# A change to a kernel

A Trainium2 kernel in raw Bass. Each change is traced through the code before it is run; then its result is given, and at the end why.

## The inputs

The reference program's inputs, by name, type and shape:

~~~text
x: float32 [32, 64, 256]
ctx_512: float32 [32, 1601, 128]
L0_xattn_Wq: float32 [256, 256]
L0_xattn_bq: float32 [256]
L0_xattn_Wk: float32 [128, 256]
L0_xattn_bk: float32 [256]
L0_xattn_Wv: float32 [128, 256]
L0_xattn_bv: float32 [256]
L0_xattn_Wo: float32 [256, 256]
L0_xattn_bo: float32 [256]
L0_attn_w_qkv: float32 [256, 768]
L0_ffn_gate_w: float32 [8, 256]
L0_ffn_rms_w: float32 [256]
L0_ffn_W1: float32 [8, 704, 256]
L0_ffn_W2: float32 [8, 704, 256]
L0_ffn_W3: float32 [8, 256, 704]
L1_xattn_Wq: float32 [256, 256]
L1_xattn_Wkv: float32 [512, 128]
L1_xattn_Wo: float32 [256, 256]
L1_attn_W_in: float32 [1024, 256]
L1_attn_W_out: float32 [256, 512]
L1_attn_conv_w_fwd: float32 [512, 4]
L1_attn_conv_b_fwd: float32 [512]
L1_attn_Wx_fwd: float32 [96, 512]
L1_attn_Wdt_fwd: float32 [512, 64]
L1_attn_bdt_fwd: float32 [512]
L1_attn_A_log_fwd: float32 [512, 16]
L1_attn_D_fwd: float32 [512]
L1_attn_conv_w_rev: float32 [512, 4]
L1_attn_conv_b_rev: float32 [512]
L1_attn_Wx_rev: float32 [96, 512]
L1_attn_Wdt_rev: float32 [512, 64]
L1_attn_bdt_rev: float32 [512]
L1_attn_A_log_rev: float32 [512, 16]
L1_attn_D_rev: float32 [512]
L1_ffn_wi_w: float32 [1024, 256]
L1_ffn_wo_w: float32 [256, 1024]
L1_ffn_lora_As: float32 [8, 16, 256]
L1_ffn_lora_Bs: float32 [8, 1024, 16]
L1_ffn_top_k_indices: int32 [2]
L1_ffn_top_k_values: float32 [2]
~~~

## The kernel

This version passes the check below. Parts that the changes do not touch are left out, as marked.

~~~python
import concourse.bass as bass
from concourse import mybir
from concourse.alu_op_type import AluOpType as ALU
from contextlib import ExitStack
F32 = mybir.dt.float32
F32R = mybir.dt.float32r
U32 = mybir.dt.uint32
I32 = mybir.dt.int32
ACT = mybir.ActivationFunctionType
AX = mybir.AxisListType
ds = bass.ds
P = 128
B, LQ, D = 32, 64, 256
LKV, DC = 1601, 128
H, DH = 16, 16
TOK = B * LQ
NT = TOK // P
KD = D // P
NB = 512
NBLK = TOK // NB
TPB = NB // P
# ... lines 22 to 25 left out
NE, DE = 8, 704
# ... lines 27 to 33 left out
DI, NS, KC, R = 512, 16, 4, 64
CI = DI // P
# ... lines 36 to 39 left out
    def sb(name, shape, dt=F32):
        return ctx.enter_context(nc.sbuf_tensor(name, shape, dt))
    def ps(name, shape, dt=F32):
        return ctx.enter_context(nc.psum_tensor(name, shape, dt))
    def sem(name):
        s = ctx.enter_context(nc.semaphore(name))
        sem.taken.append(s)
        return s
    sem.taken = []
# ... lines 49 to 61 left out
def layer_norm(nc, tag, x_sb, xnT, ident, rms=None, rows=None, loads=None):
    UT = 4
    with ExitStack() as ctx:
        sb, ps, sem = alloc(nc, ctx)
# ... lines 66 to 178 left out
    sb, ps, sem = alloc(nc, ctx)
# ... lines 180 to 199 left out
        for n, (c, blk) in enumerate(parts):
# ... lines 201 to 209 left out
        for n, (c, blk) in enumerate(parts):
# ... lines 211 to 213 left out
def cross_attention(nc, tag, x_sb, ident, x_sel, pair_mask, ctxT, wq, wk, wv, wo, bq, bv, bo):
# ... lines 215 to 254 left out
    ORDER = PROLOGUE + [op for s in range(STEPS) for op in step_ops(s)] + [("P", STEPS - 1), ("S", B - 1), ("W", B // 2 - 1)]
    AT = {op: n for n, op in enumerate(ORDER)}
    READS = {"act": 0, "dve": 0}
    READ = []
# ... lines 259 to 262 left out
    with ExitStack() as ctx:
        sb, ps, sem = alloc(nc, ctx)
# ... lines 265 to 334 left out
        bias = sb(f"{tag}_bias", [P, D])
# ... lines 336 to 338 left out
        const_done = sem(f"{tag}_const_done")
# ... lines 340 to 343 left out
        act_free = sem(f"{tag}_act_free")
        dve_free = sem(f"{tag}_dve_free")
        max_done = sem(f"{tag}_max_done")
        score_ready = [sem(f"{tag}_score_ready{ph}") for ph in range(2)]
        exp_done = sem(f"{tag}_exp_done")
# ... lines 349 to 352 left out
        def bank(op):
            return misc_ps[:, AT[op] % NMB, :]
        def last_maximum(b, n):
            return max((("M", b, n, j) for j in range(QUADS)), key=lambda op: AT[op])
        def made(e, op):
            e.wait_ge(misc_ready, AT[op] + 1)
        def read_out(e, op):
            reader, n = READ[AT[op]]
            e.wait_ge(act_free if reader == "act" else dve_free, n)
# ... lines 362 to 369 left out
        def _(pe):
            def open_bank(op):
                if AT[op] >= NMB:
                    read_out(pe, ORDER[AT[op] - NMB])
                return bank(op)
# ... lines 375 to 418 left out
            def spread_sums(op):
                b = op[1]
                dst = open_bank(op)
# ... lines 422 to 424 left out
            def project_out(op):
                dst = open_bank(op)
# ... lines 427 to 431 left out
            def weigh(op):
                s = op[1]
                g = s % NG
                dst = open_bank(op)
# ... lines 436 to 438 left out
                for h, i in enumerate(mine):
                    for r in range(GROUPS):
                        c, half = r // 2, r % 2
# ... lines 442 to 448 left out
            def scores(s):
# ... lines 450 to 463 left out
                def score(n, strips):
                    h, c = parts[n]
                    for j in strips:
                        rows = slice(j * 32, (j + 1) * 32)
# ... lines 468 to 526 left out
        def _(act):
# ... lines 528 to 536 left out
            def keep_values(op):
                g = op[1] % NG
                rows, n = slice(0, keys(tiles(g)[0])), len(tiles(g))
# ... lines 540 to 550 left out
            for s in range(STEPS):
                u, g = divmod(s, NG)
                rows, n = slice(0, keys(tiles(g)[0])), len(tiles(g)) * 2 * P
# ... lines 554 to 606 left out
        def _(dve):
# ... lines 608 to 626 left out
            HALF = GROUPS * LQ // 2
            def invert(op, half):
                read_out(dve, op)
                of = slice(half * HALF, (half + 1) * HALF)
# ... lines 631 to 639 left out
            def gather(op):
                b, g = divmod(op[1], NG)
                total = u_sb[:, b % 2, :, :].rearrange("p r q -> p (r q)")
                made(dve, op)
                if g == 0:
                    nc.vector.tensor_copy(total, bank(op)[:, 0:GROUPS * LQ]).then_inc(dve_free, 1)
                else:
                    read_out(dve, ("P", op[1] - 1))
                    nc.vector.tensor_tensor(total, bank(op)[:, 0:GROUPS * LQ], total, ALU.add).then_inc(dve_free, 1)
# ... lines 649 to 686 left out
def self_attention(nc, x_sb, ident, a):
    QUADS = 4
    HEAD_PAIRS = D // (2 * DH)
    HALF = HEAD_PAIRS // 2
    VB = 3
    with ExitStack() as ctx:
        sb, ps, sem = alloc(nc, ctx)
# ... lines 694 to 733 left out
        x_done = sem("s_x_done")
        block = open_block(nc, ctx, sem)
        FOLDS = 3
        def tokens(t):
            return slice(t * P, (t + 1) * P)
# ... lines 739 to 745 left out
        def _(pool):
            def add_up(t):
                pool.wait_ge(probs_done, t + 1)
                if t > 0:
                    pool.wait_ge(sums_done, t)
                w = probs[:, t % 2, :, :, :].rearrange("p n s k -> p (n s) k")
                nc.gpsimd.tensor_tensor(folded[:, :, 0:32], w[:, :, 0:32], w[:, :, 32:64], ALU.add).then_inc(fold_done, 1)
                pool.wait_ge(fold_done, FOLDS * t + 1)
                nc.gpsimd.tensor_tensor(folded[:, :, 0:16], folded[:, :, 0:16], folded[:, :, 16:32], ALU.add
                                        ).then_inc(fold_done, 1)
                pool.wait_ge(fold_done, FOLDS * t + 2)
                nc.gpsimd.tensor_tensor(folded[:, :, 0:8], folded[:, :, 0:8], folded[:, :, 8:16], ALU.add
                                        ).then_inc(fold_done, 1)
# ... lines 759 to 770 left out
        def _(pe):
            def project(t):
                if t > 0:
                    pe.wait_ge(kept, t)
                for c in range(2 * KD):
                    for k in range(KD):
                        ins = nc.tensor.matmul(qk_ps[:, c, :], w_sb[:, k, c * P:(c + 1) * P], xnT[:, k, tokens(t)],
                                               start=k == 0, stop=k == KD - 1)
                ins.then_inc(qk_done, 1)
                if t > 0:
                    pe.wait_ge(v_done, t)
                for k in range(KD):
                    ins = nc.tensor.matmul(value_ps[:, 0:D], xnT[:, k, tokens(t)], w_sb[:, k, 2 * D:3 * D],
                                           start=k == 0, stop=k == KD - 1)
                ins.then_inc(value_done, 1)
            def scores(t):
# ... lines 787 to 789 left out
                for c in range(KD):
                    for s in range(2):
                        for j in range(QUADS):
                            rows = slice(j * 32, (j + 1) * 32)
# ... lines 794 to 798 left out
            def turn(t):
                pe.wait_ge(probs_done, t + 1)
                for half in range(2):
                    if t + half > 0:
                        pe.wait_ge(pT_done, 2 * t + half)
                    for i in range(HALF):
                        ins = nc.tensor.transpose(
                            pT_ps[:, i, :], probs[:, t % 2, half * HALF + i, :, :].rearrange("p s k -> p (s k)"),
                            ident[:, :])
                    ins.then_inc(trans_done, 1)
# ... lines 809 to 834 left out
        def _(act):
            def keep(t):
# ... lines 837 to 839 left out
                for h in range(2):
                    nc.scalar.activation(qz[:, t % 2, :, h, :],
                                         qk_ps[:, 0:KD, :].rearrange("p c (s q) -> p (c s) q", q=LQ), ACT.Copy,
                                         scale=mask[:, h:h + 1])
# ... lines 844 to 876 left out
        def _(dve):
# ... lines 878 to 889 left out
            def divide(t):
# ... lines 891 to 901 left out
                for s in range(2):
                    for h in range(2):
                        own = rows_of(h)
# ... lines 905 to 918 left out
        sb, ps, sem = alloc(nc, ctx)
# ... lines 920 to 940 left out
        sb, ps, inner_sem = alloc(nc, ctx)
# ... lines 942 to 969 left out
def route(nc, ctx, x_sb, ident, a, w1, w2, w3, rms_w, prob, slot, block_expert, slot_rows,
          rms_in, w_in, zeroed, zero_out, scattered):
    sb, ps, sem = alloc(nc, ctx)
    xnT = normed(nc, ctx, "m")
    rows = sb("m_rows", [P, NT, D])
# ... lines 975 to 1006 left out
    first = sb("m_first", [P, NT, NE])
# ... lines 1008 to 1014 left out
    before = sb("m_before", [P, NE, NT])
# ... lines 1016 to 1119 left out
def expert_blocks(nc, ctx, ident, w1, w2, w3, rms_w, block_expert, slot_rows, slot_out, w_in, scattered, stored):
    sb, ps, sem = alloc(nc, ctx)
    HN = DE // 2
    rows = sb("m_block_rows", [P, 2, D])
    yT = sb("m_yT", [P, 2, KD, P])
    gate = sb("m_gate", [P, 2, HN])
# ... lines 1126 to 1134 left out
    rows_turned = sem("m_rows_turned")
# ... lines 1136 to 1142 left out
    out_done = sem("m_out_done")
# ... lines 1144 to 1147 left out
    def steps(engine, step):
# ... lines 1149 to 1158 left out
    def _(sp):
# ... lines 1160 to 1162 left out
        def step(pair, j, b):
            n = pair * 2 + j
            if exists(b, 2):
                sp.wait_ge(rows_turned, n + 1)
                load(pair * 2 + 2, j)
            sp.wait_ge(out_done, n + 1)
            sp.dma_start(slot_out.rearrange("(b p) d -> b p d", p=P)[ds(n, 1), :, :].rearrange("b p d -> p (b d)"),
                         out[:, j, :]).then_inc(stored[j], 16)
# ... lines 1171 to 1174 left out
    def _(pe):
        def turn_rows(pair, j):
            n = pair * 2 + j
            pe.wait_ge(rows_in[j], pair * 16 + 16)
            pe.wait_ge(yT_done, n)
            for c in range(KD):
                ins = nc.tensor.transpose(yT_ps[:, c * P:(c + 1) * P], rows[:, j, c * P:(c + 1) * P], ident[:, :])
            ins.then_inc(rows_turned, 1)
# ... lines 1183 to 1195 left out
        def step(pair, j, b):
            n = pair * 2 + j
            pe.wait_ge(h_done, n + 1)
            pe.wait_ge(hT_done, n * 2)
            for c in range(EC):
                m = ELAST if c == EC - 1 else P
                ins = nc.tensor.transpose(hT_ps[0:m, c // CB, c % CB * P:(c % CB + 1) * P],
                                          h[:, :, :].rearrange("p a n -> p (a n)")[:, c * P:c * P + m], ident[:, :])
                if c in (CB - 1, EC - 1):
                    ins.then_inc(h_turned, 1)
            if exists(b, 1):
                products(pair + (1 if j else 0), 1 - j)
            if exists(b, 2):
                turn_rows(pair + 1, j)
            e = pe.value_load(block_expert[0:1, ds(n, 1)], min_val=0, max_val=NE - 1)
            pe.wait_ge(hT_done, n * 2 + 2)
            pe.wait_ge(out_done, n)
            for c in range(EC):
                m = ELAST if c == EC - 1 else P
                ins = nc.tensor.matmul(out_ps[:, 0:D], hT[0:m, c, :],
                                       w3[0:m, ds(e, 1), c, :].rearrange("p e n -> p (e n)"),
                                       start=c == 0, stop=c == EC - 1)
            ins.then_inc(out_made, 1)
# ... lines 1219 to 1224 left out
    def _(act):
        def take_rows(n, j):
            act.wait_ge(rows_turned, n + 1)
            for c in range(KD):
                ins = nc.scalar.activation(yT[:, j, c, :], yT_ps[:, c * P:(c + 1) * P], ACT.Copy, scale=rms_w[:, c:c + 1])
            ins.then_inc(yT_done, 1)
        def silu(n):
            act.wait_ge(up_done, n + 1)
            act.wait_ge(h_done, n)
            nc.scalar.activation(gate[:, :, :], up_ps[:, :, 0:HN], ACT.Silu).then_inc(gate_done, 1)
        def step(pair, j, b):
            n = pair * 2 + j
            act.wait_ge(h_turned, n * 2 + 1)
            act.wait_ge(out_made, n)
            nc.scalar.activation(hT[:, 0:CB, :].rearrange("p c n -> p (c n)"), hT_ps[:, 0, :], ACT.Copy
                                 ).then_inc(hT_done, 1)
            if exists(b, 1):
                silu(n + 1)
            if exists(b, 2):
                take_rows(n + 2, j)
# ... lines 1245 to 1247 left out
        steps(act, step)
    @block.vector
    def _(dve):
        def hidden(n):
            dve.wait_ge(gate_done, n + 1)
            dve.wait_ge(h_turned, n * 2)
            nc.vector.tensor_tensor(h[:, :, :], mul_ps[:, :, 0:HN], gate[:, :, :], ALU.mult).then_inc(h_done, 1)
        def step(pair, j, b):
            n = pair * 2 + j
            dve.wait_ge(h_turned, n * 2 + 2)
            dve.wait_ge(out_made, n)
            nc.vector.tensor_copy(hT[:, CB, :], hT_ps[:, 1, 0:P])
            nc.vector.tensor_copy(hT[0:ELAST, CB + 1, :], hT_ps[0:ELAST, 1, P:2 * P]).then_inc(hT_done, 1)
            if exists(b, 1):
                hidden(n + 1)
            dve.wait_ge(out_made, n + 1)
            if b is None or b > 1:
                dve.wait_ge(stored[j], pair * 16)
            nc.vector.tensor_copy(out[:, j, :], out_ps[:, 0:D]).then_inc(out_done, 1)
        hidden(0)
        steps(dve, step)
def mamba(nc, x_sb, ident, a):
    with ExitStack() as ctx:
        sb, _, outer_sem = alloc(nc, ctx)
# ... lines 1272 to 1289 stand in the diff
    with ExitStack() as ctx:
# ... lines 1291 to 1296 stand in the diff
            sp.dma_start(win[:, :, :], a["b_win"]).then_inc(w_in, 16)
            sp.dma_start(wout[:, :, :], a["b_wout"]).then_inc(dir_in, 16)
            for d, tag in enumerate("fr"):
                sp.dma_start(wx[:, d, :, :], a[f"b{tag}_wx"]).then_inc(dir_in, 16)
                sp.dma_start(wdt[:, d, :], a[f"b{tag}_wdt"]).then_inc(dir_in, 16)
                sp.dma_start(vecs[:, d, :, :], a[f"b{tag}_vecs"]).then_inc(dir_in, 16)
                sp.dma_start(a_log[:, d, :, :], a[f"b{tag}_a_log"]).then_inc(dir_in, 16)
        layer_norm(nc, "ln_b", x_sb, xnT, ident, loads=loads)
        x_ps = ps("b_x_ps", [P, 2, NB])
        z_ps = ps("b_z_ps", [P, 2, NB])
        dbl_ps = ps("b_dbl_ps", [ROWS, 2, NB])
        zeroed = sem("b_zeroed")
        x_done = sem("b_x_done")
# ... lines 1310 to 1319 left out
        def _(sp):
            with sp.Fori(0, NBLK) as blk:
                for d in range(2):
                    tokens = ds(blk * NB, NB)
                    sp.wait_ge(rows_done, blk * 2 + d + 3)
                    sp.dma_start(b_rows[d, :, tokens], xdbl[R:R + NS, d, tokens]).then_inc(rows_out, 16)
            sp.wait_ge(rows_out, NBLK * 2 * 16)
        @block.tensor
        def _(pe):
            pe.wait_ge(w_in, 16)
            pe.wait_ge(dir_in, 16 * DIR_LOADS)
            pe.sem_inc(x_moved, 2)
            pe.sem_inc(z_moved, 2)
            pe.sem_inc(rows_done, 2)
# ... lines 1334 to 1356 left out
        def _(act):
            act.wait_ge(zeroed, 1)
            def silu(blk, c):
                for d in range(2):
                    act.wait_ge(conv_step, blk * (CI * 2 * KC) + (c * 2 * KC + 2 * (KC - 1) + d + 1))
                    t = xc[:, d, c, ds(blk * NB, NB)]
                    nc.scalar.activation(t, t, ACT.Silu).then_inc(xc_done, 1)
            def take_rows(blk):
                for d in range(2):
                    act.wait_ge(dbl_done, blk * 2 + d + 1)
                    nc.scalar.activation(xdbl[:, d, ds(blk * NB, NB)], dbl_ps[:, d, :], ACT.Copy).then_inc(rows_done, 1)
            def input_block(blk, first=False):
                for c in range(CI):
                    act.wait_ge(x_done, blk * CI + (c + 1))
                    if not first or c > 1:
                        act.wait_ge(conv_step, blk * (CI * 2 * KC) + (c - 1) * 2 * KC)
                    nc.scalar.activation(xpad[:, c % 2, :, KC - 1:KC - 1 + LQ], by_sequence(x_ps[:, c % 2, :]), ACT.Copy
                                         ).then_inc(x_moved, 1)
                    act.wait_ge(z_done, blk * CI + (c + 1))
                    nc.scalar.activation(zs[:, c, ds(blk * NB, NB)], z_ps[:, c % 2, :], ACT.Silu).then_inc(z_moved, 1)
                    if c > 0:
                        silu(blk, c - 1)
                    elif not first:
                        silu(blk - 1, CI - 1)
                    if c == CI - 1 and not first:
                        take_rows(blk - 1)
            input_block(0, first=True)
            with act.Fori(1, NBLK) as blk:
                input_block(blk)
            silu(NBLK - 1, CI - 1)
            take_rows(NBLK - 1)
        @block.vector
        def _(dve):
            nc.vector.memset(xpad[:, :, :, 0:KC - 1], 0.0)
            nc.vector.memset(xpad[:, :, :, KC - 1 + LQ:], 0.0).then_inc(zeroed, 1)
            def convolve(blk, c):
                dve.wait_ge(x_moved, blk * CI + (c + 3))
                for tap in range(KC):
                    for d in range(2):
                        out = by_sequence(xc[:, d, c, ds(blk * NB, NB)])
                        off = KC - 1 - tap + KC - 1 if d else tap
                        window = xpad[:, c % 2, :, off:off + LQ]
                        if tap == 0:
                            ins = nc.vector.tensor_scalar(out, window, vecs[:, d, c, 0:1], vecs[:, d, c, KC:KC + 1],
                                                          ALU.mult, ALU.add)
                        else:
                            dve.wait_ge(conv_step, blk * (CI * 2 * KC) + (c * 2 * KC + 2 * (tap - 1) + d + 1))
                            ins = nc.vector.scalar_tensor_tensor(out, window, vecs[:, d, c, tap:tap + 1], out,
                                                                 ALU.mult, ALU.add)
                        ins.then_inc(conv_step, 1)
            dve.wait_ge(dir_in, 16 * DIR_LOADS)
            for c in range(CI):
                convolve(0, c)
            with dve.Fori(1, NBLK) as blk:
                for c in range(CI):
                    convolve(blk, c)
# ... lines 1413 to 1431 stand in the diff
    decay_ps = ps("b_decay_ps", [P, 2, NB])
    a_done = sem("b_a_done")
# ... lines 1434 to 1458 stand in the diff
        return p // NBLK, p % NBLK
    def inside(p):
# ... lines 1461 to 1615 stand in the diff
            for c in range(CI):
                ins = nc.vector.tensor_scalar(diag[:, d, c, :], ident[:, :], vecs[:, d, c, KC + 2:KC + 3], None, ALU.mult)
# ... lines 1618 to 1686 stand in the diff
        sb, ps, sem = alloc(nc, ctx)
        xnT = normed(nc, ctx, "f")
        wi = sb("f_wi", [P, KD, FF])
        wo = sb("f_wo", [P, CF, D])
        wk = sb("f_wk", [P, TOPK, KD, FF])
        lora_a = sb("f_lora_a", [RANK, TOPK, D])
        lora_b = sb("f_lora_b", [RANK, TOPK, FF])
        index = sb("f_index", [1, TOPK], I32)
        value = sb("f_value", [P, TOPK])
        i_in = sem("f_i_in")
        w_in = sem("f_w_in")
        lora_in = sem("f_lora_in")
        def loads(sp):
            sp.dma_start(index[:, :], a["f_index"]).then_inc(i_in, 16)
# ... lines 1701 to 1704 left out
            for k in range(TOPK):
                e = sp.value_load(index[0:1, k:k + 1], min_val=0, max_val=NE - 1)
# ... lines 1707 to 1710 left out
        layer_norm(nc, "ln_f", x_sb, xnT, ident, loads=loads)
# ... lines 1712 to 1724 left out
        out_ps = ps("f_out_ps", [P, TPB, NB])
# ... lines 1726 to 1740 left out
        x_done = sem("f_x_done")
# ... lines 1742 to 1744 left out
        def part(blk):
            return slice(blk * NB, (blk + 1) * NB)
        @block.tensor
        def _(pe):
            for free, n in ((h0_done, 2), (h1_done, 2), (h_done, 2), (h_lo_done, 2), (h_used, CF), (x_done, TPB)):
                pe.sem_inc(free, n)
# ... lines 1751 to 1757 left out
            with pe.Fori(0, NBLK) as blk:
# ... lines 1759 to 1770 left out
                pe.wait_ge(x_done, blk * TPB + TPB)
                for c in range(CF):
                    pe.wait_ge(h_lo_done, blk * CF + c + 3)
                    for i in range(TPB):
                        rows = slice(i * P, (i + 1) * P)
# ... lines 1776 to 1780 left out
        def _(act):
            def split_x(blk):
                nc.scalar.activation(x_hi[:, :, part(blk)], xnT[:, :, part(blk)], ACT.Copy).then_inc(x_hi_done, 1)
            split_x(0)
            for n, (k, c, cols) in enumerate(LORA):
                act.wait_ge(wk_done, n + 1)
                nc.scalar.activation(wk_hi[:, k, c, cols], wk[:, k, c, cols], ACT.Copy).then_inc(wk_hi_done, 1)
            act.wait_ge(w_in, 48)
            nc.scalar.activation(wo_hi[:, :, :], wo[:, :, :], ACT.Copy).then_inc(wo_hi_done, 1)
# ... lines 1790 to 1804 left out
        def _(dve):
# ... lines 1806 to 1832 left out
            with dve.Fori(0, NBLK) as blk:
# ... lines 1834 to 1847 left out
                for i in range(TPB):
                    x_t = x_sb[:, ds(blk * TPB + i, 1), :].rearrange("p a d -> p (a d)")
                    nc.vector.tensor_tensor(x_t, out_ps[:, i, 0:D], x_t, ALU.add).then_inc(x_done, 1)
def program(nc, a, out):
    with ExitStack() as ctx:
        sb, ps, sem = alloc(nc, ctx)
        x_sb = sb("x", [P, NT, D])
        ident = sb("ident", [P, P])
# ... lines 1856 to 1947 left out
~~~

## The check

Each version is built for the chip and then run in the instruction-level simulator with its race detector on. The run must end, and the outputs must be finite and agree with the reference within bounds. A version can fail by a data race, a semaphore race, a deadlock, NaN or inf, wrong values, a read of memory that it has not written, or a refusal by the build. The simulator fills memory that was never written with NaN and refuses most reads of bytes that still belong to an earlier tile.

## Change 1, to the kernel above

~~~diff
--- before.py
+++ after.py
@@ -1272,18 +1272,17 @@
         zs = sb("b_zs", [P, CI, TOK])
         xc = sb("b_xc", [P, 2, CI, TOK])
         xdbl = sb("b_xdbl", [R + 2 * NS, 2, TOK])
-        wx = sb("b_wx", [P, 2, CI, R + 2 * NS])
         wdt = sb("b_wdt", [R, 2, DI])
         wout = sb("b_wout", [P, CI, D])
         vecs = sb("b_vecs", [P, 2, CI, KC + 3])
         a_log = sb("b_a_log", [P, 2, CI, NS])
         b_rows = nc.dram_tensor("b_b_rows", (2, NS, TOK), F32, kind="Internal").ap()
         dir_in = outer_sem("b_dir_in")
-        project(nc, x_sb, ident, a, zs, xc, xdbl, wx, wdt, wout, vecs, a_log, b_rows, dir_in)
+        project(nc, x_sb, ident, a, zs, xc, xdbl, wdt, wout, vecs, a_log, b_rows, dir_in)
         recur(nc, ctx, outer_sem, x_sb, ident, zs, xc, xdbl, wdt, wout, vecs, a_log, b_rows)
 def by_sequence(ap):
     return ap.rearrange("p (s l) -> p s l", l=LQ)
-def project(nc, x_sb, ident, a, zs, xc, xdbl, wx, wdt, wout, vecs, a_log, b_rows, dir_in):
+def project(nc, x_sb, ident, a, zs, xc, xdbl, wdt, wout, vecs, a_log, b_rows, dir_in):
     SEQ = NB // LQ
     DIR_LOADS = 9
     ROWS = R + 2 * NS
@@ -1291,6 +1290,7 @@
         sb, ps, sem = alloc(nc, ctx)
         xnT = normed(nc, ctx, "b")
         win = sb("b_win", [P, KD, 2 * DI])
+        wx = sb("b_wx", [P, 2, CI, R + 2 * NS])
         xpad = sb("b_xpad", [P, 2, SEQ, PADL])
         w_in = sem("b_win_in")
         def loads(sp):
@@ -1413,19 +1413,22 @@
 def recur(nc, ctx, outer_sem, x_sb, ident, zs, xc, xdbl, wdt, wout, vecs, a_log, b_rows):
     sb, ps, sem = alloc(nc, ctx)
     PASSES = 2 * NBLK
-    TPH = TPB // 2
-    BY_ACT = TPB - 1
-    PARTS = NS * BY_ACT + 1
-    a_neg = sb("b_a_neg", [P, 2, CI, NS])
+    STATES = PASSES * NS
+    FIRST = 2
+    CAP = 80.0
+    TURNED = (1, 0, 3, 2)
+    READ = (0, 3, 2)
+    SUMMED = 1
+    OH = D // 2
+    a_neg = a_log
     diag = sb("b_diag", [P, 2, CI, P])
-    table = sb("b_table", [P, 1])
-    dt = sb("b_dt", [P, CI, NB])
+    dt = sb("b_dt", [P, 2, CI, NB])
     dtx = sb("b_dtx", [P, CI, NB])
     b_all = sb("b_b_all", [P, 2, NB])
     c_turned = sb("b_c_turned", [P, 2, NT, NS])
-    drive = sb("b_drive", [P, 2, CI, NB])
+    drive = sb("b_drive", [P, 3, 2, NB])
     state = sb("b_state", [P, 2, CI, NB])
-    read = sb("b_read", [P, BY_ACT, DI])
+    read = sb("b_read", [P, len(READ), DI])
     total = sb("b_total", [P, DI])
     acc_ps = ps("b_acc_ps", [P, CI, NB])
     turn_ps = ps("b_turn_ps", [P, 2, NB])
@@ -1434,25 +1437,21 @@
     const_done = sem("b_const_done")
     b_in = [sem(f"b_b_in{j}") for j in range(2)]
     step_done = sem("b_step_done")
-    abs_done = sem("b_abs_done")
+    raw_done = sem("b_raw_done")
+    cap_done = sem("b_cap_done")
     exp_done = sem("b_exp_done")
-    soft_done = sem("b_soft_done")
-    relu_done = sem("b_relu_done")
+    log_done = sem("b_log_done")
     dt_done = sem("b_dt_done")
     dtx_done = sem("b_dtx_done")
-    rows_turned = sem("b_rows_turned")
-    c_done = sem("b_c_done")
     edge_done = sem("b_edge_done")
     decay_done = sem("b_decay_done")
     drive_done = sem("b_drive_done")
     state_done = sem("b_state_done")
     turn_done = sem("b_turn_done")
-    read_done = sem("b_read_done")
-    total_done = sem("b_total_done")
+    act_free = sem("b_act_free")
+    dve_free = sem("b_dve_free")
     acc_done = sem("b_acc_done")
     y_done = sem("b_y_done")
-    out_done = sem("b_out_done")
-    x_done = sem("b_x_done")
     sem.taken.extend(outer_sem.taken)
     block = open_block(nc, ctx, sem)
     def direction(p):
@@ -1461,155 +1460,264 @@
         return slice(0, LQ - 1) if direction(p)[0] else slice(1, LQ)
     def tokens(p):
         return slice(direction(p)[1] * NB, (direction(p)[1] + 1) * NB)
-    def c_of(p, n, i):
+    def scratch(q):
+        return state[:, q, :, :] if q < FIRST else xc[:, 0, :, 0:NB]
+    def extra(k):
+        p, n = divmod(k, NS)
+        if n == 0 or n >= NS - 3:
+            return ("skip", 0 if n == 0 else n - (NS - 4))
+        if p == 0:
+            return None
+        steps, outs = ((1, 2, 11, 12), 3) if p == 1 else ((1, 2, 3, 4), 5)
+        if n in steps:
+            return ("step", p + 1, steps.index(n)) if p + 1 < PASSES else None
+        if outs <= n < outs + 2 * TPB:
+            return ("out", p - 1) + divmod(n - outs, 2)
+        return None
+    def softplus_at(p):
+        return ((13, 14), (14, 14, 15, 15), 15, 15) if p == 1 else ((6, 8), (7, 8, 9, 10), 11, 14)
+    USES = [("rows", d) for d in range(2)]
+    for k in range(STATES):
+        USES += [("tile", k, i) for i in TURNED]
+        if extra(k) is not None and extra(k)[0] != "skip":
+            USES.append(extra(k))
+    USES += [("out", PASSES - 1, i, h) for i in range(TPB) for h in range(2)]
+    AT = {use: n for n, use in enumerate(USES)}
+    READS = {"act": 0, "dve": 0}
+    READ_AT = {}
+    for use in USES:
+        by = "dve" if use[0] == "out" or use[0] == "tile" and use[2] == SUMMED else "act"
+        READS[by] += 1
+        READ_AT[use] = (by, READS[by])
+    SUMS = []
+    for k in range(STATES):
+        if k > 0:
+            SUMS.append(("read", k - 1, 2))
+        if k > 0 and k % NS == 0:
+            SUMS.append(("total", k // NS - 1))
+        SUMS += [("read", k, 0), ("read", k, 1)]
+    SUMS += [("read", STATES - 1, 2), ("total", PASSES - 1)]
+    SUM_AT = {s: n + 1 for n, s in enumerate(SUMS)}
+    def bank(use):
+        return turn_ps[:, AT[use] % 2, :]
+    def made(e, use):
+        e.wait_ge(turn_done, AT[use] + 1)
+    def read_out(e, use):
+        by, n = READ_AT[use]
+        e.wait_ge(act_free if by == "act" else dve_free, n)
+    def c_of(k, i):
+        p, n = divmod(k, NS)
         d, blk = direction(p)
         return c_turned[:, d, blk * TPB + i, n:n + 1]
-    STATES = [(p, n) for p in range(PASSES) for n in range(NS)]
     @block.sync
     def _(sp):
-        for k, (p, n) in enumerate(STATES):
+        for k in range(STATES):
+            p, n = divmod(k, NS)
             if k >= 2:
-                sp.wait_ge(drive_done, (k - 1) * CI)
+                sp.wait_ge(drive_done, (k - 1) * 2)
             sp.dma_start(b_all[:, k % 2, :], b_rows[direction(p)[0], n:n + 1, tokens(p)].rearrange("n t -> (n t)")
                          .partition_broadcast(P)).then_inc(b_in[k % 2], 16)
     @block.tensor
     def _(pe):
-        pe.wait_ge(const_done, 1)
+        def open_bank(use):
+            if AT[use] >= 2:
+                read_out(pe, USES[AT[use] - 2])
+            return bank(use)
+        def step(q, c, dst):
+            d = direction(q)[0]
+            return nc.tensor.matmul(dst, wdt[:, d, c * P:(c + 1) * P], xdbl[0:R, d, tokens(q)], start=True, stop=True)
         def turn_rows():
             own = slice(R, R + 2 * NS)
             for d in range(2):
+                dst = open_bank(("rows", d))
                 for t in range(NT):
-                    ins = nc.tensor.transpose(turn_ps[:, d, t * 2 * NS:(t + 1) * 2 * NS], xdbl[own, d, t * P:(t + 1) * P],
+                    ins = nc.tensor.transpose(dst[:, t * 2 * NS:(t + 1) * 2 * NS], xdbl[own, d, t * P:(t + 1) * P],
                                               ident[own, own])
-            ins.then_inc(rows_turned, 1)
+                ins.then_inc(turn_done, 1)
         def turn(k, i):
-            if i == 0:
-                pe.wait_ge(state_done, (k + 1) * CI)
-            if i >= 2:
-                pe.wait_ge(read_done, k * BY_ACT + i - 1)
-            elif k > 0 and i == 0:
-                pe.wait_ge(read_done, k * BY_ACT)
-            elif k > 0:
-                pe.wait_ge(total_done, k)
+            dst = open_bank(("tile", k, i))
             for c in range(CI):
-                ins = nc.tensor.transpose(turn_ps[:, i % 2, c * P:(c + 1) * P], state[:, k % 2, c, i * P:(i + 1) * P],
-                                          ident[:, :])
+                ins = nc.tensor.transpose(dst[:, c * P:(c + 1) * P], state[:, k % 2, c, i * P:(i + 1) * P], ident[:, :])
             ins.then_inc(turn_done, 1)
-        def add_up(i, part):
+        def add_up(i, part, first=False):
             for c in range(CI):
                 ins = nc.tensor.matmul(acc_ps[:, c, i * P:(i + 1) * P], part[:, c * P:(c + 1) * P], ident[:, :],
-                                       start=False, stop=True, skip_group_check=True)
+                                       start=first, stop=True, skip_group_check=True)
             ins.then_inc(acc_done, 1)
-        def gather(k, i):
-            pe.wait_ge(read_done, k * BY_ACT + i + 1)
-            add_up(i, read[:, i, :])
-        def output(p):
+        def gather(k, r):
+            p, n = divmod(k, NS)
+            if n == 0 and r == 0:
+                if p > 0:
+                    pe.wait_ge(y_done, p * CI)
+                else:
+                    pe.wait_ge(raw_done, FIRST * CI)
+            read_out(pe, ("tile", k, READ[r]))
+            add_up(READ[r], read[:, r, :], first=n == 0 and r == 0)
+        def add_total(p):
+            read_out(pe, ("tile", (p + 1) * NS - 1, SUMMED))
+            add_up(SUMMED, total)
+        def output(use):
+            _, p, i, h = use
             d, blk = direction(p)
-            for i in range(TPB):
-                for c in range(CI):
-                    t = blk * TPB + i
-                    ins = nc.tensor.matmul(turn_ps[:, i // TPH, i % TPH * D:(i % TPH + 1) * D],
-                                           xc[:, d, c, t * P:(t + 1) * P], wout[:, c, :], start=c == 0, stop=c == CI - 1)
-                if i % TPH == TPH - 1:
-                    ins.then_inc(out_done, 1)
-        for p in range(PASSES):
-            d, blk = direction(p)
+            t = blk * TPB + i
+            dst = open_bank(use)
+            pe.wait_ge(y_done, (p + 1) * CI)
             for c in range(CI):
-                if p > 0:
-                    pe.wait_ge(y_done, (p - 1) * CI + c + 1)
-                nc.tensor.matmul(acc_ps[:, c, :], wdt[:, d, c * P:(c + 1) * P], xdbl[0:R, d, tokens(p)],
-                                 start=True, stop=True).then_inc(step_done, 1)
-            if p > 0:
-                output(p - 1)
+                ins = nc.tensor.matmul(dst[:, 0:OH], xc[:, d, c, t * P:(t + 1) * P], wout[:, c, h * OH:(h + 1) * OH],
+                                       start=c == 0, stop=c == CI - 1)
+            ins.then_inc(turn_done, 1)
+        def besides(k):
+            use = extra(k)
+            p = k // NS
+            if use is None:
+                return
+            if use[0] == "skip":
+                c = use[1]
+                nc.tensor.matmul(acc_ps[:, c, :], diag[:, direction(p)[0], c, :], xc[:, direction(p)[0], c, tokens(p)],
+                                 start=False, stop=True, skip_group_check=True)
+            elif use[0] == "step":
+                step(use[1], use[2], open_bank(use)).then_inc(turn_done, 1)
             else:
-                turn_rows()
+                output(use)
+        pe.wait_ge(const_done, 1)
+        for q in range(FIRST):
             for c in range(CI):
-                pe.wait_ge(relu_done, p * CI + c + 1)
-                nc.tensor.matmul(acc_ps[:, c, :], diag[:, d, c, :], xc[:, d, c, tokens(p)], start=True, stop=True)
-            if p > 0:
-                pe.wait_ge(x_done, p * 2)
-            else:
-                pe.wait_ge(c_done, 1)
-            for n in range(NS):
-                k = p * NS + n
-                turn(k, 0)
-                turn(k, 1)
-                if n > 0:
-                    gather(k - 1, 2)
-                turn(k, 2)
-                gather(k, 0)
-                turn(k, 3)
-                gather(k, 1)
-            gather((p + 1) * NS - 1, 2)
-            pe.wait_ge(total_done, (p + 1) * NS)
-            add_up(BY_ACT, total)
-        pe.wait_ge(y_done, PASSES * CI)
-        output(PASSES - 1)
+                if q > 0:
+                    pe.wait_ge(raw_done, c + 1)
+                step(q, c, acc_ps[:, c, :]).then_inc(step_done, 1)
+        turn_rows()
+        for k in range(STATES):
+            pe.wait_ge(state_done, (k + 1) * CI)
+            turn(k, 1)
+            turn(k, 0)
+            if k > 0:
+                gather(k - 1, 2)
+            if k > 0 and k % NS == 0:
+                add_total(k // NS - 1)
+            turn(k, 3)
+            turn(k, 2)
+            gather(k, 0)
+            besides(k)
+            gather(k, 1)
+        gather(STATES - 1, 2)
+        add_total(PASSES - 1)
+        for i in range(TPB):
+            for h in range(2):
+                output(("out", PASSES - 1, i, h))
     @block.scalar
     def _(act):
-        def make_decay(p, n, c):
-            q = (p * NS + n) * CI + c
+        def make_decay(k, c):
+            p, n = divmod(k, NS)
+            q = k * CI + c
             if n == 0:
                 act.wait_ge(dt_done, p * CI + c + 1)
+            if n == 0 and direction(p)[1] == 0 and c < 2:
+                act.wait_ge(edge_done, direction(p)[0] * 2 + c + 1)
             if q >= 2:
                 act.wait_ge(state_done, q - 1)
             nc.scalar.activation(by_sequence(decay_ps[:, c % 2, :])[:, :, inside(p)],
-                                 by_sequence(dt[:, c, :])[:, :, inside(p)], ACT.Exp,
+                                 by_sequence(dt[:, p % 2, c, :])[:, :, inside(p)], ACT.Exp,
                                  scale=a_neg[:, direction(p)[0], c, n:n + 1]).then_inc(decay_done, 1)
-        def read_tile(p, n, i):
-            k = p * NS + n
-            act.wait_ge(turn_done, k * TPB + i + 1)
+        def read_tile(k, r):
+            use = ("tile", k, READ[r])
+            made(act, use)
             if k > 0:
-                act.wait_ge(acc_done, p * PARTS + (n - 1) * BY_ACT + i + 1 if n > 0 else p * PARTS)
-            nc.scalar.activation(read[:, i, :], turn_ps[:, i % 2, :], ACT.Copy, scale=c_of(p, n, i)).then_inc(read_done, 1)
-        nc.scalar.activation(a_neg[:, :, :, :], a_log[:, :, :, :], ACT.Exp).then_inc(a_done, 1)
-        for p in range(PASSES):
-            d, blk = direction(p)
-            if p > 0:
-                act.wait_ge(drive_done, p * NS * CI)
-            bias = vecs[:, d, :, KC + 1:KC + 2]
+                act.wait_ge(acc_done, SUM_AT["read", k - 1, r])
+            nc.scalar.activation(read[:, r, :], bank(use), ACT.Copy, scale=c_of(k, READ[r])).then_inc(act_free, 1)
+        def keep_step(q, c, src):
+            return nc.scalar.activation(dt[:, q % 2, c, :], src, ACT.Identity, bias=vecs[:, direction(q)[0], c, KC + 1:KC + 2]
+                                        ).then_inc(raw_done, 1)
+        def exponential(q, c):
+            act.wait_ge(cap_done, q * CI + c + 1)
+            nc.scalar.activation(scratch(q)[:, c, :], scratch(q)[:, c, :], ACT.Exp).then_inc(exp_done, 1)
+        def logarithm(q, c):
+            act.wait_ge(exp_done, q * CI + c + 1)
+            nc.scalar.activation(scratch(q)[:, c, :], scratch(q)[:, c, :], ACT.Ln, bias=1.0).then_inc(log_done, 1)
+        def besides(k):
+            use = extra(k - 1) if k > 0 else None
+            if use is not None and use[0] == "step":
+                made(act, use)
+                keep_step(use[1], use[2], bank(use))
+                act.sem_inc(act_free, 1)
+            p, n = divmod(k, NS)
+            if p > 0 and p + 1 < PASSES:
+                _, exps, logs, _ = softplus_at(p)
+                for c in range(CI):
+                    if exps[c] == n:
+                        exponential(p + 1, c)
+                if logs == n:
+                    for c in range(CI):
+                        logarithm(p + 1, c)
+        nc.scalar.activation(a_neg[:, :, :, :], a_neg[:, :, :, :], ACT.Exp).then_inc(a_done, 1)
+        for q in range(FIRST):
             for c in range(CI):
-                act.wait_ge(step_done, p * CI + c + 1)
-                nc.scalar.activation(dtx[:, c, :], acc_ps[:, c, :], ACT.Abs, bias=bias[:, c, :]).then_inc(abs_done, 1)
+                act.wait_ge(step_done, q * CI + c + 1)
+                keep_step(q, c, acc_ps[:, c, :])
+        for q in range(FIRST):
             for c in range(CI):
-                act.wait_ge(abs_done, p * CI + c + 1)
-                nc.scalar.activation(dtx[:, c, :], dtx[:, c, :], ACT.Exp, scale=-1.0).then_inc(exp_done, 1)
+                exponential(q, c)
+        for d in range(2):
+            made(act, ("rows", d))
+            nc.scalar.activation(c_turned[:, d, :, :], bank(("rows", d)).rearrange("p (t r) -> p t r", r=2 * NS)[:, :, NS:],
+                                 ACT.Copy).then_inc(act_free, 1)
+        for q in range(FIRST):
             for c in range(CI):
-                act.wait_ge(exp_done, p * CI + c + 1)
-                nc.scalar.activation(dtx[:, c, :], dtx[:, c, :], ACT.Ln, bias=1.0).then_inc(soft_done, 1)
-            if p == 0:
-                act.wait_ge(a_done, 2)
-            nc.scalar.activation(table[:, :], a_neg[:, 0, 0, 0:1], ACT.Exp)
-            act.wait_ge(edge_done, d + 1)
-            if p == 0:
-                act.wait_ge(rows_turned, 1)
-                nc.scalar.activation(c_turned[:, :, :, :],
-                                     turn_ps[:, :, :].rearrange("p d (t r) -> p d t r", r=2 * NS)[:, :, :, NS:], ACT.Copy
-                                     ).then_inc(c_done, 1)
-                act.wait_ge(c_done, 1)
-            for n in range(NS):
-                k = p * NS + n
-                for c in range(CI):
-                    make_decay(p, n, c)
-                    if n > 0 and c > 0:
-                        read_tile(p, n - 1, c - 1)
-            for i in range(BY_ACT):
-                read_tile(p, NS - 1, i)
+                logarithm(q, c)
+        act.wait_ge(a_done, 2)
+        act.wait_ge(act_free, 2)
+        for c in range(2):
+            make_decay(0, c)
+        for k in range(STATES):
+            if k > 0:
+                read_tile(k - 1, 0)
+            make_decay(k, 2)
+            if k > 0:
+                read_tile(k - 1, 1)
+            make_decay(k, 3)
+            if k > 0:
+                read_tile(k - 1, 2)
+            if k + 1 < STATES:
+                make_decay(k + 1, 0)
+            besides(k)
+            if k + 1 < STATES:
+                make_decay(k + 1, 1)
+        for r in range(len(READ)):
+            read_tile(STATES - 1, r)
     @block.gpsimd
     def _(pool):
-        def make_drive(k, c):
-            if k > 1:
-                pool.wait_ge(state_done, (k - 2) * CI + c + 2)
-            nc.gpsimd.tensor_tensor(drive[:, k % 2, c:c + 2, :], b_all[:, k % 2:k % 2 + 1, :].broadcast_to([P, 2, NB]),
-                                    dtx[:, c:c + 2, :], ALU.mult).then_inc(drive_done, 2)
-        for p in range(PASSES):
-            for n in range(NS):
-                k = p * NS + n
-                pool.wait_ge(b_in[k % 2], k // 2 * 16 + 16)
-                if n == 0:
-                    pool.wait_ge(dtx_done, p * CI + CI)
-                for c in range(0, CI, 2):
-                    make_drive(k, c)
+        def make_drive(k, half):
+            p, n = divmod(k, NS)
+            h = 2 * k + half
+            if n == 0:
+                pool.wait_ge(dtx_done, p * CI + half * 2 + 2)
+            if h >= 3:
+                pool.wait_ge(state_done, (h - 2) * 2)
+            nc.gpsimd.tensor_tensor(drive[:, h % 3, :, :], b_all[:, k % 2:k % 2 + 1, :].broadcast_to([P, 2, NB]),
+                                    dtx[:, half * 2:half * 2 + 2, :], ALU.mult).then_inc(drive_done, 1)
+        def cap(q, half):
+            pool.wait_ge(raw_done, q * CI + half * 2 + 2)
+            if q == FIRST:
+                pool.wait_ge(turn_done, AT["out", 0, TPB - 1, 1] + 1)
+            of = slice(half * 2, half * 2 + 2)
+            nc.gpsimd.tensor_scalar(scratch(q)[:, of, :], dt[:, q % 2, of, :], CAP, None, ALU.min).then_inc(cap_done, 2)
+        def larger(q, half):
+            pool.wait_ge(log_done, q * CI + half * 2 + 2)
+            of = slice(half * 2, half * 2 + 2)
+            nc.gpsimd.tensor_tensor(dt[:, q % 2, of, :], dt[:, q % 2, of, :], scratch(q)[:, of, :], ALU.max
+                                    ).then_inc(dt_done, 2)
+        for k in range(STATES):
+            p, n = divmod(k, NS)
+            pool.wait_ge(b_in[k % 2], k // 2 * 16 + 16)
+            for half in range(2):
+                make_drive(k, half)
+            if p > 0 and p + 1 < PASSES:
+                caps, _, _, largest = softplus_at(p)
+                for half in range(2):
+                    if caps[half] == n:
+                        cap(p + 1, half)
+                if largest == n:
+                    for half in range(2):
+                        larger(p + 1, half)
     @block.vector
     def _(dve):
         for d in range(2):
@@ -1618,69 +1726,88 @@
         ins.then_inc(const_done, 1)
         dve.wait_ge(a_done, 1)
         nc.vector.tensor_scalar(a_neg[:, :, :, :], a_neg[:, :, :, :], -1.0, None, ALU.mult).then_inc(a_done, 1)
-        def scan(p, n, c):
-            k = p * NS + n
-            dve.wait_ge(drive_done, k * CI + c // 2 * 2 + 2)
+        def clear_edge(d, j):
+            edge = slice(LQ - 1, LQ) if d else slice(0, 1)
+            nc.vector.memset(by_sequence(decay_ps[:, j, :])[:, :, edge], 0.0).then_inc(edge_done, 1)
+        def scan(k, c):
+            p = k // NS
+            h = 2 * k + c // 2
+            dve.wait_ge(drive_done, h + 1)
             dve.wait_ge(decay_done, k * CI + c + 1)
             if k > 1:
-                dve.wait_ge(turn_done, (k - 1) * TPB)
+                dve.wait_ge(turn_done, AT["tile", k - 2, TURNED[-1]] + 1)
             def order(ap):
                 return ap[:, ::-1] if direction(p)[0] else ap
-            nc.vector.tensor_tensor_scan(order(state[:, k % 2, c, :]), order(decay_ps[:, c % 2, :]), order(drive[:, k % 2, c, :]),
-                                         0.0, ALU.mult, ALU.add).then_inc(state_done, 1)
-        def sum_tile(p, n):
-            k = p * NS + n
-            tile = turn_ps[:, BY_ACT % 2, :]
+            nc.vector.tensor_tensor_scan(order(state[:, k % 2, c, :]), order(decay_ps[:, c % 2, :]),
+                                         order(drive[:, h % 3, c % 2, :]), 0.0, ALU.mult, ALU.add).then_inc(state_done, 1)
+        def sum_tile(k):
+            p, n = divmod(k, NS)
+            use = ("tile", k, SUMMED)
             if k == 0:
-                dve.wait_ge(c_done, 1)
-            dve.wait_ge(turn_done, (k + 1) * TPB)
+                dve.wait_ge(act_free, 2)
+            made(dve, use)
             if n == 0:
                 if p > 0:
-                    dve.wait_ge(acc_done, p * PARTS)
-                ins = nc.vector.tensor_scalar(total[:, :], tile, c_of(p, n, BY_ACT), None, ALU.mult)
+                    dve.wait_ge(acc_done, SUM_AT["total", p - 1])
+                ins = nc.vector.tensor_scalar(total[:, :], bank(use), c_of(k, SUMMED), None, ALU.mult)
             else:
-                dve.wait_ge(total_done, k)
-                ins = nc.vector.scalar_tensor_tensor(total[:, :], tile, c_of(p, n, BY_ACT), total[:, :], ALU.mult, ALU.add)
-            ins.then_inc(total_done, 1)
-        def add_output(p):
-            for i in range(2):
-                dve.wait_ge(out_done, p * 2 + i + 1)
-                t = direction(p)[1] * TPB + i * TPH
-                x_t = x_sb[:, t:t + TPH, :].rearrange("p a d -> p (a d)")
-                nc.vector.tensor_tensor(x_t, turn_ps[:, i, 0:TPH * D], x_t, ALU.add).then_inc(x_done, 1)
-        for p in range(PASSES):
-            d, blk = direction(p)
-            if blk == 0:
-                edge = slice(LQ - 1, LQ) if d else slice(0, 1)
-                for j in range(2):
-                    ins = nc.vector.memset(by_sequence(decay_ps[:, j, :])[:, :, edge], 0.0)
-                ins.then_inc(edge_done, 1)
-            for c in range(CI):
-                dve.wait_ge(abs_done, p * CI + c + 1)
-                nc.vector.tensor_scalar(dt[:, c, :], acc_ps[:, c, :], vecs[:, d, c, KC + 1:KC + 2], 0.0,
-                                        ALU.add, ALU.max).then_inc(relu_done, 1)
-            for c in range(CI + 1):
-                if c < CI:
-                    dve.wait_ge(relu_done, p * CI + c + 1)
-                    dve.wait_ge(soft_done, p * CI + c + 1)
-                    nc.vector.tensor_tensor(dt[:, c, :], dt[:, c, :], dtx[:, c, :], ALU.add).then_inc(dt_done, 1)
-                if c > 0:
-                    dve.wait_ge(dt_done, p * CI + c)
-                    nc.vector.tensor_tensor(dtx[:, c - 1, :], dt[:, c - 1, :], xc[:, d, c - 1, tokens(p)], ALU.mult
-                                            ).then_inc(dtx_done, 1)
-            if p > 0:
-                add_output(p - 1)
-            for n in range(NS):
-                for c in range(CI):
-                    if c == CI - 1 and n > 0:
-                        sum_tile(p, n - 1)
-                    scan(p, n, c)
-            sum_tile(p, NS - 1)
-            dve.wait_ge(acc_done, (p + 1) * PARTS)
+                read_out(dve, ("tile", k - 1, SUMMED))
+                ins = nc.vector.scalar_tensor_tensor(total[:, :], bank(use), c_of(k, SUMMED), total[:, :], ALU.mult, ALU.add)
+            ins.then_inc(dve_free, 1)
+        def gate(p):
+            d = direction(p)[0]
+            dve.wait_ge(acc_done, SUM_AT["total", p])
             for c in range(CI):
                 nc.vector.tensor_tensor(xc[:, d, c, tokens(p)], acc_ps[:, c, :], zs[:, c, tokens(p)], ALU.mult
                                         ).then_inc(y_done, 1)
-        add_output(PASSES - 1)
+        def make_dtx(q):
+            for c in range(CI):
+                dve.wait_ge(dt_done, q * CI + c + 1)
+                if q > 0:
+                    dve.wait_ge(drive_done, 2 * (q * NS - 1) + c // 2 + 1)
+                nc.vector.tensor_tensor(dtx[:, c, :], dt[:, q % 2, c, :], xc[:, direction(q)[0], c, tokens(q)], ALU.mult
+                                        ).then_inc(dtx_done, 1)
+        def add_output(use):
+            _, p, i, h = use
+            made(dve, use)
+            x_t = x_sb[:, direction(p)[1] * TPB + i, h * OH:(h + 1) * OH]
+            nc.vector.tensor_tensor(x_t, bank(use)[:, 0:OH], x_t, ALU.add).then_inc(dve_free, 1)
+        for j in range(2):
+            clear_edge(0, j)
+        for q in range(FIRST):
+            for c in range(CI):
+                dve.wait_ge(raw_done, q * CI + c + 1)
+                nc.vector.tensor_scalar(scratch(q)[:, c, :], dt[:, q % 2, c, :], CAP, None, ALU.min).then_inc(cap_done, 1)
+        for q in range(FIRST):
+            for c in range(CI):
+                dve.wait_ge(log_done, q * CI + c + 1)
+                nc.vector.tensor_tensor(dt[:, q % 2, c, :], dt[:, q % 2, c, :], scratch(q)[:, c, :], ALU.max
+                                        ).then_inc(dt_done, 1)
+            if q == 0:
+                make_dtx(0)
+        for k in range(STATES):
+            p, n = divmod(k, NS)
+            scan(k, 0)
+            if k > 0:
+                sum_tile(k - 1)
+            scan(k, 1)
+            if n == 1 and p > 0:
+                gate(p - 1)
+            if n == NS - 1 and p + 1 < PASSES:
+                make_dtx(p + 1)
+            scan(k, 2)
+            if k + 1 == NBLK * NS:
+                clear_edge(1, 0)
+            scan(k, 3)
+            if k + 1 == NBLK * NS:
+                clear_edge(1, 1)
+            if k > 0 and extra(k - 1) is not None and extra(k - 1)[0] == "out":
+                add_output(extra(k - 1))
+        sum_tile(STATES - 1)
+        gate(PASSES - 1)
+        for i in range(TPB):
+            for h in range(2):
+                add_output(("out", PASSES - 1, i, h))
 def feed_forward(nc, x_sb, ident, a):
     TOPK = 2
     with ExitStack() as ctx:
~~~

### Trace

1. Hunks in order.
   - `wx` moves from `mamba` into `project`.
   - `recur` gets new constants. `a_neg` becomes an alias of `a_log`, `dt` gains a parity dimension, `drive` becomes three half-slots, and `read` keeps three parts. `table` goes.
   - Semaphores `abs_done`, `soft_done`, `relu_done`, `rows_turned`, `c_done`, `read_done`, `total_done`, `out_done` and `x_done` go. `raw_done`, `cap_done`, `log_done`, `act_free` and `dve_free` come.
   - `scratch`, `extra`, `softplus_at`, `USES` and `SUMS` are new schedule tables.
   - The sync, tensor, scalar, gpsimd and vector bodies are rewritten. `turn_ps` (2 banks), `acc_ps` (4 banks) and `decay_ps` (2 banks) keep their shapes.

2. Space in `recur`, per partition. `dt` goes from 8192 to 16384 bytes, `drive` from 16384 to 12288, `a_neg` drops 512, `wx` drops 3072, and `table` drops its small slot. The net growth is at most 512 bytes. PSUM stays at 8 banks. The total cannot be formed from the printed lines, and the growth is small. In `project`, `wx` is still allocated before `loads` writes it.

3. `a_neg = a_log`: does anything read `a_log` after the in-place Exp? Scalar runs Exp in place with `a_done` +1; vector waits 1, negates, +1. Scalar reads it in `make_decay` only after `act.wait_ge(a_done, 2)`. That chain is ordered.

4. Accumulation bits in `acc_ps`. At n = 0, `gather(k, 0)` uses `first=True` on columns 0:128 of each of the four banks, which clears each bank's bits. Tiles 3, 2 and 1 and the skip product follow with `start=False`, so clear columns are overwritten and set columns are added. The skip list gives c = 0 at n = 0 and c = 1, 2, 3 at n = 13, 14, 15. Each bank gets it once.

5. Can the tensor queue block on `y_done` at k = 16? `gather(16, 0)` waits `y_done` 4, from `gate(0)`, which vector reaches at k = 17 after scans (17,0), (17,1) and `sum_tile(16)`. `add_total(0)` comes earlier in the tensor queue, tile (16,1) is turned first, and decays (17,0) and (17,1) need only tiles of state 15 and scans of state 16. This wait resolves.

6. Bank rotation of `turn_ps`. `USES` has rows 0 and 1, then tiles 1, 0, 3, 2 and an extra; the tensor queue issues `turn(k, 1)`, `turn(k, 0)`, `turn(k, 3)`, `turn(k, 2)`, then `besides(k)`. Each open waits for the reader of the use two places back, and the `act_free` numbering (tiles 0, 3, 2, then a step) matches scalar's program order.

7. The step read is signalled oddly: `keep_step(...)` carries `.then_inc(raw_done, 1)`, then comes `act.sem_inc(act_free, 1)`. First use: `extra(17)` = ("step", 2, 0), read in `besides(18)`. `turn(18, 0)` reuses that bank after `read_out` of the step. The Trainium skill's PSUM page says that an increment on a sequencer instruction can fire while the engine instruction is still in flight. The tensor write may therefore meet scalar's PSUM read. It is a possible race; whether this simulator lets the increment run ahead is not settled by any printed line.

8. Drive slots: h = 2k + half. At k = 2, h = 4 and 5, waiting `state_done` 4 and 6, which means the scans of h - 3 = 1 and 2 are complete. `drive_done` is +1 per half. Sync waits (k - 1)*2 before reusing `b_all[k % 2]`, which covers both halves of k - 2.

9. Scratch for q = 2 is `xc[:, 0, :, 0:NB]`, the y of pass 0. The outputs of pass 0 run at n = 3..10 of pass 1, and `cap(2, half)` waits for the last of them in `turn_done`. The last reader is closed off.

10. Softplus for q = 2, made during pass 1. `softplus_at(1)` is `((13, 14), (14, 14, 15, 15), 15, 15)`. Steps at n = 1, 2, 11, 12 give `raw_done` 12 by scalar's `besides(29)`. Pool issues `cap(2, 0)` at k = 29 and `cap(2, 1)` at k = 30. Scalar runs exponentials c = 0, 1 in `besides(30)`, and c = 2, 3 plus all four logarithms in `besides(31)`. Pool runs `larger(2, ·)` at k = 31.

11. Does scalar need the result before it reaches `besides(31)`? Its loop body at k = 31 ends `make_decay(k + 1, 0)`, `besides(k)`, `make_decay(k + 1, 1)`. The first call is `make_decay(32, 0)`: p = 2, n = 0, so `act.wait_ge(dt_done, p * CI + c + 1)` waits for 9.
    - Vector raises `dt_done` only for q in range(2), four each: 8.
    - The ninth comes from `larger(2, 0)` on gpsimd, which first waits `log_done` at q*CI + half*2 + 2 = 10.
    - `log_done` is 8 after the startup logarithms. Numbers 9 and 10 come from `logarithm(2, 0)` and `logarithm(2, 1)`, which sit in `besides(31)`, behind the blocked `make_decay(32, 0)` in the same scalar stream.
    The cycle is scalar → `dt_done` 9 → gpsimd → `log_done` 10 → scalar.

12. Could another increment fill either count? `dt_done` is incremented only in vector's startup loop and in `larger`; `log_done` only in `logarithm`. The earlier startup calls are all counted. Nothing else supplies them.

13. Contrast with later passes: `softplus_at(p)` for p ≥ 2 puts logarithms at n = 11 and `larger` at n = 14, before `make_decay` of the next pass at n = 15. Only the pass 1 table puts the logarithms in the last state. Vector also halts at k = 31, since `make_dtx(2)` waits `dt_done` 9.

14. Weighing. The cycle of step 11 depends on no timing and must stop the run at the boundary of passes 1 and 2. The bank reuse of step 7 comes earlier in program order, at k = 18, but depends on how a bare increment is ordered; if it is treated as early, a race would be reported instead. The certain fault ranks first: a deadlock is forecast, with the scalar queue stuck on `dt_done` 9.

Verdict before the run: it deadlocks (chance of passing: 3 in 100).

### Result

The version was refused by the build.

~~~text
AssertionError: tensor_tensor on nc.gpsimd: max with in0 dt.float32, in1 dt.float32 and out dt.float32 has no Pool-engine datapath: with a floating-point out the Pool engine runs only pow, or add, subtract and mult on floating-point inputs (neuron-cc: NCC_IBIR766 "the Pool engine only supports pow/add/subtract/mult for float TensorTensor", or NCC_IXCG966 / NCC_IXCG083 when in0 is a 32- or 64-bit integer); use nc.vector.tensor_tensor
  line 1282, in mamba: recur(nc, ctx, outer_sem, x_sb, ident, zs, xc, xdbl, wdt, wout, vecs, a_log, b_rows)
  line 1686, in recur: @block.gpsimd
  line 1720, in _: larger(p + 1, half)
  line 1706, in larger: nc.gpsimd.tensor_tensor(dt[:, q % 2, of, :], dt[:, q % 2, of, :], scratch(q)[:, of, :], ALU.max
~~~

## Trying a fix

The message refuses `max` on `nc.gpsimd` with float32 inputs and output: the Pool engine's float `tensor_tensor` runs only pow, add, subtract and mult. The change's `larger` issues `ALU.max` on `dt` and `scratch(q)` there, first for q = 2. The startup loop already runs the same maximum on `nc.vector`, so `larger` moves there, before `make_dtx`, with its waits and counts.

The move alone keeps step 11's cycle: scalar blocks in `make_decay(32, 0)` on `dt_done` 9 before issuing the logarithms in `besides(31)`. Hence pass 1's last exponentials and logarithms go to n = 14, after both caps can be issued.

Step 7's bare `act_free` increment is no completion signal either; a wait on that step's `raw_done` supplies one. No other printed Pool `tensor_tensor` uses max.

~~~diff
--- before.py
+++ after.py
@@ -1476,5 +1476,5 @@
         return None
     def softplus_at(p):
-        return ((13, 14), (14, 14, 15, 15), 15, 15) if p == 1 else ((6, 8), (7, 8, 9, 10), 11, 14)
+        return ((13, 14), (14, 14, 14, 14), 14, 15) if p == 1 else ((6, 8), (7, 8, 9, 10), 11, 14)
     USES = [("rows", d) for d in range(2)]
     for k in range(STATES):
@@ -1639,4 +1639,5 @@
                 made(act, use)
                 keep_step(use[1], use[2], bank(use))
+                act.wait_ge(raw_done, use[1] * CI + use[2] + 1)
                 act.sem_inc(act_free, 1)
             p, n = divmod(k, NS)
@@ -1701,9 +1702,4 @@
             of = slice(half * 2, half * 2 + 2)
             nc.gpsimd.tensor_scalar(scratch(q)[:, of, :], dt[:, q % 2, of, :], CAP, None, ALU.min).then_inc(cap_done, 2)
-        def larger(q, half):
-            pool.wait_ge(log_done, q * CI + half * 2 + 2)
-            of = slice(half * 2, half * 2 + 2)
-            nc.gpsimd.tensor_tensor(dt[:, q % 2, of, :], dt[:, q % 2, of, :], scratch(q)[:, of, :], ALU.max
-                                    ).then_inc(dt_done, 2)
         for k in range(STATES):
             p, n = divmod(k, NS)
@@ -1712,11 +1708,8 @@
                 make_drive(k, half)
             if p > 0 and p + 1 < PASSES:
-                caps, _, _, largest = softplus_at(p)
+                caps = softplus_at(p)[0]
                 for half in range(2):
                     if caps[half] == n:
                         cap(p + 1, half)
-                if largest == n:
-                    for half in range(2):
-                        larger(p + 1, half)
     @block.vector
     def _(dve):
@@ -1768,4 +1761,9 @@
                 nc.vector.tensor_tensor(dtx[:, c, :], dt[:, q % 2, c, :], xc[:, direction(q)[0], c, tokens(q)], ALU.mult
                                         ).then_inc(dtx_done, 1)
+        def larger(q, half):
+            dve.wait_ge(log_done, q * CI + half * 2 + 2)
+            of = slice(half * 2, half * 2 + 2)
+            nc.vector.tensor_tensor(dt[:, q % 2, of, :], dt[:, q % 2, of, :], scratch(q)[:, of, :], ALU.max
+                                    ).then_inc(dt_done, 2)
         def add_output(use):
             _, p, i, h = use
@@ -1794,4 +1792,7 @@
             if n == 1 and p > 0:
                 gate(p - 1)
+            if p > 0 and p + 1 < PASSES and softplus_at(p)[3] == n:
+                for half in range(2):
+                    larger(p + 1, half)
             if n == NS - 1 and p + 1 < PASSES:
                 make_dtx(p + 1)
~~~

Vector accepts the maximum, by the build's message. At k = 31 its `log_done` counts come from `besides(30)`, so `dt_done` 9 no longer depends on the blocked scalar call. Reuse of `scratch` by `cap(3, 0)` stays ordered: pool first passes `dtx_done` 12, which follows `larger`. The main risks are a hidden fault in the rewritten schedule, the 512-byte growth and numerical agreement; no new storage is added, so passing is more likely than not. Chance of passing: 72 in 100.

The patched version failed with a data race.

~~~text
RaceCondition: Single-core race (core 0)
WRITE(b_decay_ps) without proper synchronization with prior op READ(b_decay_ps) which is DVE instruction #3851, but this WRITE is only synchronized with DVE instructions through #3844.
Prior Instruction I-64845 : DVE TensorScalarPtr wait:S[b_turn_done]>=286 out=[dt.float32@b_state_set+3072:[[4096, 128], [1, 512]]] in=[dt.float32@b_decay_ps_set:[[1024, 128], [1, 512]], 0, dt.float32@b_drive_set+1024:[[3072, 128], [1, 512]]] op0=AluOpType.mult reverse0=False op1=AluOpType.add reverse1=False apply_transpose=False is_tensor_scalar_addr=False is_scalar_tensor_tensor=True is_tensor_tensor_scan=True negate_second_output=False  update:S[b_state_done]++1
Current Instruction I-64846 : DVE Memset out=[dt.float32@b_decay_ps_set+63:[[1024, 128], [64, 8]]] mode=Const constant=0  update:S[b_edge_done]++1
~~~

### A second try, on top of the first

The first fault is gone: the build passes and the simulator is past the step 11 boundary. Another fault, hidden until now, shows. The prior read is a scan: `state` offset 3072 is parity 1, c = 2, and `drive` offset 1024 is slot 1, h = 127, so it is `scan(63, 2)`. The write at offset 63 is `clear_edge(1, 0)`, which the change issues straight behind it. Vector's sync covers instructions only through #3844, while the scan is #3851; queue order is not completion. That scan raises `state_done` to 63*4 + 3 = 255, so the memset has to wait for 255. `clear_edge(1, 1)` follows `scan(63, 3)` alike and needs 256. A wait inside `clear_edge`, for d = 1 only, covers both; the startup calls precede every scan.

~~~diff
--- before.py
+++ after.py
@@ -1722,4 +1722,6 @@
         def clear_edge(d, j):
             edge = slice(LQ - 1, LQ) if d else slice(0, 1)
+            if d:
+                dve.wait_ge(state_done, NBLK * NS * CI - 1 + j)
             nc.vector.memset(by_sequence(decay_ps[:, j, :])[:, :, edge], 0.0).then_inc(edge_done, 1)
         def scan(k, c):
~~~

With NBLK = 4, NS = 16 and CI = 4 the waits are 255 for j = 0 and 256 for j = 1, each raised by the scan issued just before, so neither can block for good. Scalar still waits for `edge_done` 3 and 4 before it fills those banks. The second direction repeats schedule already run in the first; the remaining risks are its reversed scans, the final outputs and numerical agreement. Chance of passing: 85 in 100.

The patched version passed the check.

The run confirms that the patched version builds, ends and agrees with the reference; it was not run on a chip. The patch cures the refusal and the data race. The logarithms' move and the `raw_done` wait were not tested alone, so no run shows either to be necessary; by the counts of step 11 the cycle would stand without the move. It gives up the maximum on Pool, and each memset of the second direction now waits for its scan to complete. By the code, the cycle could also be cut by calling `besides(k)` before `make_decay(k + 1, 0)`; that was not run.

## Why change 1 failed

The rule comes from the build's message: a Pool `tensor_tensor` with a floating-point output has no max. Before the change, vector formed the positive part with `tensor_scalar` and added the logarithm with `ALU.add`; Pool in `recur` only multiplied.

The second run's rule, from the race detector: a vector instruction that overwrites what an earlier vector instruction reads needs a wait, direct or by way of other engines, that covers that read, or an explicit drain between the two. Before the change, vector's `acc_done` wait at the end of each pass stood between the scans and the memset.

On a chip. The build refuses this version, so no program exists and nothing reaches a chip.

The trace in hindsight. No step tested operand legality. Steps 10 and 11 handled `larger` only as a source of `dt_done` and never looked at `ALU.max` beside `nc.gpsimd.tensor_tensor`. The other Pool `tensor_tensor` lines printed use only `ALU.add` and `ALU.mult`, so the new operation stood out. Step 14 then ranked a run-time hang first, although a refusal by the build precedes any run.

The cycle in step 11 recounts correctly, but no run reached it: the patched version puts the logarithms at n = 14, in `besides(30)`. Step 7's bare `act.sem_inc(act_free, 1)` was not run either; the patched version puts a wait on `raw_done` in front of it.

No step looked at `clear_edge` beside the scans. The memset for the second direction was moved straight behind a scan of the same bank with no wait between them, and the second run stopped there.

To carry over. When a change gives the Pool engine a new `tensor_tensor`, check its ALU operation and dtypes before tracing semaphores: by this message a floating-point output allows only pow, add, subtract and mult, and add, subtract and mult only on floating-point inputs. When it moves a write behind a read of the same bytes on one engine, look for a wait between the two, direct or by way of other engines, that covers the read, or for an explicit drain between them.
